# A change to a kernel

A Trainium2 kernel in raw Bass. Each change is traced through the code before it is run; then its result is given, and at the end why.

## The inputs

From the reference program:

~~~python
kernel_name = 'mk_decoder_postln_d1_seqx_r4_68b6b9'
~~~

The reference program's inputs, by name, type and shape:

~~~text
x: float32 [16, 112, 256]
ctx_1024: float32 [16, 375, 256]
L0_attn_ln0_w: float32 [256]
L0_attn_ln0_b: float32 [256]
L0_attn_ln1_w: float32 [4, 256]
L0_attn_ln1_b: float32 [4, 256]
L0_attn_ln2_w: float32 [4, 256]
L0_attn_ln2_b: float32 [4, 256]
L0_attn_time_decay: float32 [4, 256]
L0_attn_time_first: float32 [4, 256]
L0_attn_tmk: float32 [4, 256]
L0_attn_tmv: float32 [4, 256]
L0_attn_tmr: float32 [4, 256]
L0_attn_Wk: float32 [4, 256, 256]
L0_attn_Wv: float32 [4, 256, 256]
L0_attn_Wr: float32 [4, 256, 256]
L0_attn_Wo: float32 [4, 256, 256]
L0_attn_cmk: float32 [4, 256]
L0_attn_cmr: float32 [4, 256]
L0_attn_Wck: float32 [4, 1024, 256]
L0_attn_Wcv: float32 [4, 256, 1024]
L0_attn_Wcr: float32 [4, 256, 256]
L0_xattn_Wq: float32 [256, 256]
L0_xattn_bq: float32 [256]
L0_xattn_Wk: float32 [256, 256]
L0_xattn_bk: float32 [256]
L0_xattn_Wv: float32 [256, 256]
L0_xattn_bv: float32 [256]
L0_xattn_Wp: float32 [256, 256]
L0_xattn_bp: float32 [256]
L0_ffn_w_router: float32 [256, 8]
L0_ffn_w_gating: float32 [256, 8]
L0_ffn_w_gate: float32 [8, 256, 1024]
L0_ffn_w_up: float32 [8, 256, 1024]
L0_ffn_w_down: float32 [8, 1024, 256]
~~~

## The kernel

This version passes the check below. Parts that the changes do not touch are left out, as marked.

~~~python
from contextlib import ExitStack
import concourse.bass as bass
from concourse import mybir
from concourse.alu_op_type import AluOpType as ALU
FP32 = mybir.dt.float32
F32R = mybir.dt.float32r
ACT = mybir.ActivationFunctionType
AX = mybir.AxisListType
P = 128
B, T, C = 16, 112, 256
L, F = 4, 1024
CB = C // P
G = 4
GROUPS = B // G
STEPS = L * GROUPS
T1 = T + 1
EPS = 1e-5
NEVER = -1e38
# ... lines 19 to 25 stand in the diff
S = 375
STILES = 3
ST = S // STILES
CG = 2
H, D = 16, 16
E = 8
FB = F // P // 2
WH = 2 * CB * FB * P + FB * C
GATE_TEMP = 0.1
N = B * T
TILES = N // P
# ... lines 37 to 46 left out
def logits_out(act, out, g, tiles):
    act.activation(g["logit"][:, :, tiles.start:tiles.stop, :].rearrange("p w k e -> p k w e"),
                   out[:, 0:len(tiles) * 2 * E].rearrange("p (k w e) -> p k w e", w=2, e=E), ACT.Copy)\
# ... lines 50 to 61 left out
def load_context(engine, io, ct, ct_in, j):
    engine.dma_start(ct[j % 2], io["ctx_t"][:, :, j * CG * S:(j + 1) * CG * S]).then_inc(ct_in[j % 2], 16)
def rwkv_phase(nc, g, io):
    ctx = ExitStack()
    with ctx:
        def sb(name, shape, dt=FP32):
            return ctx.enter_context(nc.sbuf_tensor(name, shape, dt))
        def sem(name):
            return ctx.enter_context(nc.semaphore(name))
        x = g["x"]
        ident = g["ident"]
# ... lines 73 to 80 stand in the diff
        xn = {1: sb("xn1", [T, G, C]), 2: sb("xn2", [T, G, C])}
        st = {k: sb(f"st{k}", [T, G // 2, 6]) for k in (0, 1, 2)}
        moments = {k: st[k][:].rearrange("p i (e n) -> p (i e) n", n=3) for k in (0, 1, 2)}
        mean = {k: moments[k][:, :, 1] for k in (0, 1, 2)}
        m2 = {k: moments[k][:, :, 2] for k in (0, 1, 2)}
        lnv = {k: sb(f"lnv{k}", [T, G]) for k in (0, 1, 2)}
# ... lines 87 to 96 stand in the diff
        pp = sb("pp", [P, CB, G, T1])
# ... lines 98 to 118 stand in the diff
        lnlog = {k: sem(f"lnlog{k}") for k in (0, 1, 2)}
        lny0 = {k: sem(f"lny0{k}") for k in (0, 1, 2)}
# ... lines 121 to 127 stand in the diff
        arg_ready, side_ready, exp_ready = sem("arg_ready"), sem("side_ready"), sem("exp_ready")
        den_ready, num_ready, denlog, rec_ready = sem("den_ready"), sem("num_ready"), sem("denlog"), sem("rec_ready")
        wkv_ready = sem("wkv_ready")
        wo_done = sem("wo_done")
        ck_done, relu_done, square_done = sem("ck_done"), sem("relu_done"), sem("square_done")
        kfh_ready, kfl_ready = sem("kfh_ready"), sem("kfl_ready")
        cr_done, cth_ready = sem("cr_done"), sem("cth_ready")
        cv_done, cq_done, x_done = sem("cv_done"), sem("cq_done"), sem("x_done")
        dve_step = sem("dve_step")
        KVR = (1, 2, 0)
        HIDDEN = (1, 0, 2, 1)
        def valid(m):
            return 0 <= m < STEPS
# ... lines 141 to 150 left out
            pool.wait_ge(const_set, 10)
            pool.memset(reset[:, :, 0:1], 2 * NEVER).then_inc(const_set, 1)
            pool.affine_select(out=ident[:], in_=ident[:], compare_op=ALU.not_equal, fill=1.0, base=0,
                               pattern=[[-1, P]], channel_multiplier=1).then_inc(const_set, 1)
        @block.sync
        def _(sp):
            xv = io["x"].rearrange("b t c -> t b c")
            for c in range(GROUPS):
                sp.dma_start(x[:, c * G:(c + 1) * G, :], xv[:, c * G:(c + 1) * G, :]).then_inc(x_in[c], 16)
                if c == 0:
                    sp.dma_start(ln0w[:], io["ln0_w"].partition_broadcast(T)).then_inc(params_in, 16)
# ... lines 162 to 176 stand in the diff
                    load_stage(l, "ck")
                for n, tile, used, per in uses:
# ... lines 179 to 186 stand in the diff
            sp.dma_start(g["wkv"][:], io["wkv"]).then_inc(g["wkv_in"], 16)
            load_context(sp, io, g["ct"], g["ct_in"], 0)
        @block.vector
        def _(dve):
            steps = [0]
            def did(ins):
                ins.then_inc(dve_step, 1)
                steps[0] += 1
                return steps[0]
            def after(n):
                dve.wait_ge(dve_step, n)
            def chunk(m):
                c = m % GROUPS
                return x[:, c * G:(c + 1) * G, :]
            def param(m, b, name):
                return prm[:, m // GROUPS, b, PRM[name]:PRM[name] + 1]
            def stats(k, xc):
                for i in range(G // 2):
                    dve.bn_stats(st[k][:, i, :], xc[:, 2 * i:2 * i + 2, :].rearrange("p g c -> p c g"))\
                        .then_inc(lnstat[k], 1)
            def rsqrt(k, m):
                dve.wait_ge(lny0[k], m + 1)
# ... lines 209 to 232 stand in the diff
                after(n)
                after(did(dve.tensor_tensor(xc, xc, ln0b[:].unsqueeze(1).broadcast_to([T, G, C]), ALU.add)))
            def difference(k, m):
                n = 0
                if m:
                    dve.wait_ge(*((kvr_done, 3 * m) if k == 1 else (cr_done, m)))
                if k == 2:
                    dve.wait_ge(mix1_ready, 6 * min(m + 3, STEPS))
                if k == 1:
                    dve.wait_ge(h_ready[1], CB * (m + 1))
                    return did(dve.tensor_tensor(tokens(diff), at(h[1], 1), at(h[1], 0), ALU.subtract))
                for b in range(CB):
                    dve.wait_ge(h_ready[k], CB * m + b + 1)
                    n = did(dve.tensor_tensor(diff[:, b], h[k][:, b, :, 1:T1], h[k][:, b, :, 0:T], ALU.subtract))
                return n
            def mix(k, m, names, params, done, n):
                after(n)
                for name, mu in zip(names, params):
                    for b in range(CB):
                        dve.scalar_tensor_tensor(mixed[name][:, b], diff[:, b], param(m, b, mu),
                                                 h[k][:, b, :, 0:T], ALU.mult, ALU.add).then_inc(done, 1)
# ... lines 254 to 259 left out
            def wkv_arguments(m):
# ... lines 261 to 269 left out
                dve.tensor_tensor(tokens(dp), at(pp, 0), at(pp, 1), ALU.subtract).then_inc(arg_ready, 1)
                dve.tensor_tensor(tokens(dk), at(kp, 1), at(pp, 1), ALU.subtract).then_inc(arg_ready, 1)
                for b in range(CB):
                    dve.scalar_tensor_tensor(du[:, b], kp[:, b, :, 1:T1], param(m, b, "u"),
                                             pp[:, b, :, 0:T], ALU.add, ALU.subtract).then_inc(arg_ready, 1)
            def wkv_sums(m):
                dve.wait_ge(exp_ready, 4 * m + 3)
                did(dve.tensor_tensor_scan(flat(bb), flat(e1b), flat(e2b), 0.0, ALU.mult, ALU.add))
                dve.wait_ge(v_out, m + 1)
                n = did(dve.tensor_tensor(at(aa, 1), at(e2b, 1), tokens(v), ALU.mult))
                after(n)
                did(dve.tensor_tensor_scan(flat(aa), flat(e1b), flat(aa), 0.0, ALU.mult, ALU.add))
            def wkv_denominator(m):
                dve.wait_ge(exp_ready, 4 * m + 4)
# ... lines 284 to 289 stand in the diff
                after(n)
                dve.scalar_tensor_tensor(du[:], th[:], 1.0, du[:], ALU.add, ALU.mult).then_inc(num_ready, 1)
            def wkv_out(m):
                dve.wait_ge(rec_ready, m + 1)
                after(did(dve.tensor_tensor(tokens(dk), tokens(dp), at(e1b, 1), ALU.mult)))
                n = did(dve.scalar_tensor_tensor(tokens(dk), tokens(dk), 2.0, at(e1b, 1), ALU.subtract, ALU.mult))
                dve.wait_ge(num_ready, m + 1)
                after(n)
                dve.scalar_tensor_tensor(tokens(rw[m % 2]), tokens(rw[m % 2]), -0.5, tokens(dk), ALU.mult, ALU.mult)\
                    .then_inc(wkv_ready, 1)
            def add_wkv(m):
                xc = chunk(m)
                dve.wait_ge(wo_done, m + 1)
                return did(dve.tensor_tensor(xc.rearrange("p (i g) c -> p i (g c)", i=2),
                                             xc.rearrange("p (i g) c -> p i (g c)", i=2), pair[0][0:T], ALU.add))
            def low_ck(m):
                dve.wait_ge(ckh_ready, m + 1)
# ... lines 307 to 314 stand in the diff
                if count:
                    dve.wait_ge(used, count)
                dve.tensor_tensor(tile[:], stage[:, 0:tile.shape[1]], high[:], ALU.subtract).then_inc(wlo_ready, 1)
            def gate_channel(m):
                for i in range(2):
                    g2 = slice(2 * i, 2 * i + 2)
                    if i == 0:
                        dve.wait_ge(cth_ready, m + 1)
                    dve.wait_ge(cv_done, 2 * m + i + 1)
                    dve.scalar_tensor_tensor(cth[:, g2], cth[:, g2], 1.0,
                                             pair[3][0:T, i].rearrange("p (g c) -> p g c", c=C),
                                             ALU.add, ALU.mult).then_inc(cq_done, 1)
            def add_channel(m):
                xc = chunk(m)
                for i in range(2):
                    g2 = slice(2 * i, 2 * i + 2)
                    dve.wait_ge(cq_done, 2 * m + i + 1)
                    dve.scalar_tensor_tensor(xc[:, g2], cth[:, g2], 0.5, xc[:, g2], ALU.mult, ALU.add)\
# ... lines 333 to 339 left out
                dve.tensor_scalar(prm[:, :, :, p:p + 1], prm[:, :, :, p:p + 1], UNIT, None, ALU.mult).then_inc(w_ready, 1)
            dve.wait_ge(w_ready, 3)
            first_norm(0)
            for s in range(-3, STEPS + 1):
                if valid(s):
                    after(add_wkv(s))
                    stats(2, chunk(s))
                    if s % GROUPS == 0:
                        l = s // GROUPS
                        low_weights(2 * l, wckl, wckh, ck_done, 4 * GROUPS * l)
                if valid(s + 1):
# ... lines 351 to 357 stand in the diff
                if valid(s):
                    n = difference(2, s)
                    mix(2, s, ("cr",), ("cmr",), mix2_ready, n)
                if valid(s - 1):
                    gate_channel(s - 1)
                if valid(s):
                    mix(2, s, ("ck",), ("cmk",), mix2_ready, n)
                if valid(s + 1):
                    wkv_numerator(s + 1)
                if valid(s - 1):
# ... lines 368 to 370 left out
                if valid(s + 3):
                    if s + 3 >= GROUPS:
                        dve.wait_ge(x_done, 2 * (s + 3 - GROUPS + 1))
                    stats(1, chunk(s + 3))
                if valid(s + 1):
                    wkv_out(s + 1)
                if valid(s + 2):
                    wkv_arguments(s + 2)
                if valid(s) and s % GROUPS == 0:
                    l = s // GROUPS
                    low_weights(2 * l + 1, wcvl, wcvh, cv_done, 2 * GROUPS * l)
                if valid(s):
# ... lines 383 to 394 stand in the diff
        def _(act):
            def param(m, b, name):
                return prm[:, m // GROUPS, b, PRM[name]:PRM[name] + 1]
            def padded(t):
                return t.rearrange("p (g t) -> p g t", t=T)
            def rsqrt0(k, m):
                act.wait_ge(lnstat[k], G // 2 * (m + 1))
                act.activation(lnv[k][:], m2[k], ACT.Ln, bias=eps[0:T, :], scale=1.0 / C).then_inc(lnlog[k], 1)
                act.wait_ge(lnlog[k], m + 1)
                act.activation(y0[k][:], lnv[k][:], ACT.Exp, scale=-0.5).then_inc(lny0[k], 1)
            def norm_out(k, m, banks, w, b_):
                for b in range(CB):
# ... lines 407 to 419 stand in the diff
                               scale=scale).then_inc(done, 1)
            def high_ck(m):
                act.wait_ge(mix2_ready, 4 * m + 4)
# ... lines 423 to 443 stand in the diff
                    act.wait_ge(used, count)
                act.activation(tile[:], stage[:, 0:tile.shape[1]], ACT.Copy).then_inc(whi_ready, 1)
            def wkv_exp(m, what):
                act.wait_ge(arg_ready, 4 * m + (what + 1 if what < 2 else 4))
                if what == 0:
                    for b in range(CB):
                        act.activation(e1b[:, b, :, 1:T1], dp[:, b], ACT.Exp, bias=param(m, b, "w"))\
                            .then_inc(exp_ready, 1)
                elif what == 1:
                    act.activation(e2b[:, :, :, 1:T1], dk[:], ACT.Exp).then_inc(exp_ready, 1)
                else:
                    act.activation(eu[:], rw[m % 2][:], ACT.Relu, bias=most[:], scale=-1.0).then_inc(side_ready, 1)
                    act.wait_ge(side_ready, m + 1)
                    act.activation(eu[:], eu[:], ACT.Exp, bias=most[:], scale=-1.0).then_inc(exp_ready, 1)
            def reciprocal0(m):
# ... lines 459 to 461 left out
                act.activation(rec, lnden, ACT.Exp, scale=-1.0).then_inc(rec_ready, 1)
            def gate(m):
                act.wait_ge(cr_done, m + 1)
                if m:
                    act.wait_ge(x_done, 2 * m)
                act.activation(cth[:], pair[3][0:T].rearrange("p i (g c) -> p (i g) c", c=C), ACT.Tanh,
                               scale=0.5).then_inc(cth_ready, 1)
# ... lines 469 to 471 left out
            act.activation(prm[:, :, :, PRM["w"]:PRM["w"] + 1], prm[:, :, :, PRM["td"]:PRM["td"] + 1],
                           ACT.Exp).then_inc(wexp_done, 1)
            act.wait_ge(w_ready, 3)
            rsqrt0(0, 0)
            for s in range(-3, STEPS + 1):
                if valid(s) and s % GROUPS == 0:
                    l = s // GROUPS
                    high_weights(2 * l, wckh, ck_done, 4 * GROUPS * l)
                if valid(s + 1):
                    wkv_exp(s + 1, 2)
# ... lines 482 to 488 stand in the diff
                    norm_out(1, s + 2, pair[2], "ln1w", "ln1b")
                if valid(s):
                    norm_out(2, s, pair[0], "ln2w", "ln2b")
                if s < 0:
                    rsqrt0(1, s + 3)
                if valid(s + 2):
                    out(s + 2, 0, kp[:, :, :, 1:T1], k_out)
                if valid(s):
                    high_ck(s)
                if valid(s + 2):
# ... lines 499 to 518 left out
                if valid(s) and s % GROUPS == 0:
                    l = s // GROUPS
                    high_weights(2 * l + 1, wcvh, cv_done, 2 * GROUPS * l)
# ... lines 522 to 527 left out
        def _(pe):
            pe.wait_ge(const_set, 12)
            def turn(k, m, banks):
                pe.wait_ge(xn_ready[k], m + 1)
                for b in range(CB):
                    for i in range(G):
                        ins = pe.transpose(banks[:, b, i * T:(i + 1) * T], xn[k][:, i, b * P:(b + 1) * P],
                                           ident[0:T, 0:T])
                    ins.then_inc(turned[k], 1)
            def project(m, which, w, src, name):
                pe.wait_ge(w_in[name], 16 * (m // GROUPS + 1))
                for o in range(CB):
                    for b in range(CB):
                        if o == 0:
                            pe.wait_ge(mix1_ready, 6 * m + CB * which + b + 1)
                        ins = pe.matmul(pair[KVR[which]][:, o, 0:G * T], w[:, b, o * P:(o + 1) * P],
# ... lines 544 to 553 left out
            def hidden(m, j):
                banks = pair[HIDDEN[j]]
                for i in range(2):
                    n = 0
                    o = (2 * j + i) * P
                    for w, a in ((wckh, ckh), (wckl, ckh), (wckh, ckl)):
                        if i == 0 and j == 0 and a is ckl:
                            pe.wait_ge(ckl_ready, m + 1)
                        for b in range(CB):
                            ins = pe.matmul(banks[:, i, 0:G * T], w[:, b * F + o:b * F + o + P], a[:, b, :],
                                            start=n == 0, stop=n == 3 * CB - 1)
                            n += 1
                ins.then_inc(ck_done, 1)
# ... lines 567 to 584 stand in the diff
            for s in range(-3, STEPS + 1):
                m = s
                if valid(m):
                    pe.wait_ge(w_in["o"], 16 * (m // GROUPS + 1))
                    if m:
                        pe.wait_ge(relu_done, 4 * m - 2)
                    else:
                        pe.wait_ge(th_ready, 2)
                    tokens_out(pair[0], rw[m % 2], wo, wkv_ready, m, 1).then_inc(wo_done, 1)
# ... lines 594 to 600 stand in the diff
                if valid(m):
                    if m and s < 1:
                        pe.wait_ge(v_out, m)
                    turn(1, m, pair[2])
                m = s - 1
                if valid(m):
                    channel_out(m, (3,))
                m = s
                if valid(m):
                    turn(2, m, pair[0])
                m = s + 2
                if valid(m):
                    if m == 1:
                        pe.wait_ge(k_out, 1)
                    project(m, 0, wk, mixed["k"], "k")
                    project(m, 1, wv, mixed["v"], "v")
                    if m >= 2:
                        pe.wait_ge(h_ready[2], CB * (s + 1))
                    elif m:
                        pe.wait_ge(th_ready, 1)
                    project(m, 2, wr, mixed["r"], "r")
                m = s
                if valid(m):
                    pe.wait_ge(w_in["cr"], 16 * (m // GROUPS + 1))
                    if m:
                        pe.wait_ge(cq_done, 2 * m)
                    tokens_out(pair[3], mixed["cr"], wcr, mix2_ready, 4 * m, CB).then_inc(cr_done, 1)
# ... lines 628 to 638 left out
                    pe.wait_ge(relu_done, 4 * m + 1)
                    hidden(m, 3)
def attention_phase(nc, g, io):
    ctx = ExitStack()
    with ctx:
        def sb(name, shape, dt=FP32):
            return ctx.enter_context(nc.sbuf_tensor(name, shape, dt))
        def sem(name):
            return ctx.enter_context(nc.semaphore(name))
# ... lines 648 to 663 left out
        lnv, y0, yy, rstd = ({i: sb(f"{n}{i}", [T, G]) for i in (1, 2)} for n in ("alnv", "ay0", "ayy", "arstd"))
# ... lines 665 to 680 left out
        w_in = sem("aw_in")
# ... lines 682 to 690 left out
        dve_step = sem("adve_step")
# ... lines 692 to 710 left out
        def _(sp):
            xv = io["x"].rearrange("b t c -> t b c")
            def load_x(c):
                sp.dma_start(xin[c % 2][:], xv[:, c * G:(c + 1) * G, :]).then_inc(xin_in[c % 2], 16)
            sp.dma_start(bk[:], io["bk"].partition_broadcast(ST)).then_inc(b_in, 16)
            sp.dma_start(bv[:], io["bv"].partition_broadcast(P)).then_inc(b_in, 16)
            load_x(0)
            for tile, name in ((wq, "wq"), (wp, "wp")):
                sp.dma_start(tile[:], io[name]).then_inc(w_in, 16)
            for tile, name in ((bq, "bq"), (bp, "bp")):
                sp.dma_start(tile[:], io[name].partition_broadcast(T)).then_inc(w_in, 16)
            load_x(1)
            load_context(sp, io, ct, ct_in, 1)
            sp.dma_start(g["wrt"][:], io["wrt"]).then_inc(g["wrt_in"], 16)
            load_half(sp, g["raw"][0], io, 0, 0, g["raw_in"][0])
            for j in range(2, B // CG):
                sp.wait_ge(proj_done, CG * (j - 1))
                load_context(sp, io, ct, ct_in, j)
                if j * CG % G == 0 and j * CG // G >= 2:
                    c = j * CG // G
                    sp.wait_ge(sum_done, c - 1)
                    load_x(c)
            for c in range(GROUPS):
                sp.wait_ge(x2_ready, c + 1)
                sp.dma_start(io["x2"].rearrange("(s t) c -> t s c", t=T)[:, c * G:(c + 1) * G, :],
                             x[:, c * G:(c + 1) * G, :]).then_inc(g["x2_kept"], 16)
        @block.vector
        def _(dve):
            steps = [0]
            def did(ins):
                ins.then_inc(dve_step, 1)
                steps[0] += 1
                return steps[0]
            def after(n):
                dve.wait_ge(dve_step, n)
            def chunk(c):
                return x[:, c * G:(c + 1) * G, :]
# ... lines 748 to 753 left out
            def spread(t):
                return t[:].unsqueeze(2).broadcast_to([t.shape[0], t.shape[1], D])
# ... lines 756 to 770 left out
            def k_arguments(s):
# ... lines 772 to 781 left out
                dve.tensor_tensor(heads(ks), heads(ks), spread(top), ALU.subtract).then_inc(arg_ready, 1)
# ... lines 783 to 788 left out
            def stats(i, c):
                xc = chunk(c)
                for j in range(G):
                    n = did(dve.bn_stats(st[i][:, j, :], xc[:, j, :]))
                after(n)
                for j in range(G):
                    last = dve.bn_aggr(mv[i][:, j, :], st[i][:, j, :])
                    if j < G - 1:
                        did(last)
                last.then_inc(lnstat[i], 1)
            def normalise(i, c, done):
                xc = chunk(c)
                dve.wait_ge(lny0[i], c + 1)
                after(did(dve.tensor_tensor(yy[i][:], y0[i][:], y0[i][:], ALU.mult)))
                after(did(dve.scalar_tensor_tensor(yy[i][:], mv[i][:, :, 1], EPS, yy[i][:], ALU.add, ALU.mult)))
                after(did(dve.tensor_scalar(yy[i][:], yy[i][:], -0.5, 1.5, ALU.mult, ALU.add)))
                after(did(dve.tensor_tensor(rstd[i][:], yy[i][:], y0[i][:], ALU.mult)))
                for j in range(G):
                    last = dve.tensor_scalar(xc[:, j, :], xc[:, j, :], mv[i][:, j, 0:1], rstd[i][:, j:j + 1],
                                             ALU.subtract, ALU.mult)
                    if j < G - 1:
                        did(last)
                last.then_inc(done, 1)
            def add_input(c):
                dve.wait_ge(xin_in[c % 2], 16 * (c // 2 + 1))
                dve.tensor_tensor(chunk(c), chunk(c), xin[c % 2][:], ALU.add).then_inc(sum_done, 1)
                dve.wait_ge(sum_done, c + 1)
                stats(1, c)
            def q_arguments(c):
# ... lines 818 to 823 left out
                dve.tensor_tensor(heads(q), heads(q), spread(qtop), ALU.subtract).then_inc(qarg_ready, 1)
# ... lines 825 to 829 left out
            def attend(c):
                dve.wait_ge(rden_ready, c + 1)
                after(did(dve.tensor_tensor(den[:], den[:], rden[:], ALU.mult)))
                after(did(dve.scalar_tensor_tensor(den[:], den[:], 2.0, rden[:], ALU.subtract, ALU.mult)))
# ... lines 834 to 837 left out
                dve.tensor_tensor(ot[:], qt[c % 2][:], den[:], ALU.subtract).then_inc(ot_ready, 1)
            def add_attention(c):
# ... lines 840 to 842 left out
                after(did(dve.tensor_tensor(chunk(c), chunk(c), pj[:], ALU.add)))
                stats(2, c)
            def split_x2(c):
# ... lines 846 to 848 left out
                dve.tensor_tensor(g["xl"][:, :, cols], g["x2t"][:, :, cols], g["xh"][:, :, cols], ALU.subtract)\
                    .then_inc(g["xl_ready"], 1)
            def low_weights(j):
                dve.wait_ge(g["wh_ready"], j + 1)
                dve.tensor_tensor(part(g["wl"][0], j), part(g["raw"][0], j), part(g["wh"][0], j), ALU.subtract)\
# ... lines 854 to 859 left out
            dve.wait_ge(w_in, 64)
            for n in range(SLOTS):
# ... lines 862 to 866 left out
                if i == 0 and c1 is not None:
                    add_input(c1)
                if i == 2 and c1 is not None:
                    q_normalise(c1)
                if i == 3 and c2 is not None:
# ... lines 872 to 874 left out
                if i == 0 and c1 is not None:
                    normalise(1, c1, x1_ready)
                if i == 1 and c2 is not None:
                    attend(c2)
                if i == 1 and c1 is not None:
                    q_arguments(c1)
                if i == 3 and c2 is not None:
                    normalise(2, c2, x2_ready)
# ... lines 883 to 886 left out
        def _(act):
            def v_out(s):
# ... lines 889 to 891 left out
                act.activation(v[s % 2][:, :, :, 0:P], proj[0:ST, :, C:2 * C].rearrange("p t (b c) -> p t b c", b=CB),
                               ACT.Copy).then_inc(v_ready, 1)
            def sums_out(s):
# ... lines 895 to 897 left out
                act.activation(kc[:], kvp[:, P:2 * P + 2:P + 1], ACT.Copy).then_inc(kc_ready, 1)
            def rsqrt0(i, c):
                act.wait_ge(lnstat[i], c + 1)
                act.activation(lnv[i][:], mv[i][:, :, 1], ACT.Ln, bias=eps[0:T, :]).then_inc(lnlog[i], 1)
                act.wait_ge(lnlog[i], c + 1)
                act.activation(y0[i][:], lnv[i][:], ACT.Exp, scale=-0.5).then_inc(lny0[i], 1)
            def denominator_out(c):
# ... lines 905 to 908 left out
                act.activation(den[:], abanks[:, :, 0:G * T], ACT.Copy).then_inc(den_read, 1)
                act.wait_ge(den_read, 2 * c + 1)
                act.activation(rden[:], lnden[:], ACT.Exp, scale=-1.0).then_inc(rden_ready, 1)
            def x2_out(c):
                act.wait_ge(g["x2_turned"], CB * (c + 1))
                act.activation(g["x2t"][:, :, c * G * T:(c + 1) * G * T], qbanks[:, :, 0:G * T], ACT.Copy)\
                    .then_inc(g["x2t_ready"], 1)
            def high_weights(j):
                if j == 0:
                    act.wait_ge(g["raw_in"][0], 48)
                act.activation(part(g["wh"][0], j), part(g["raw"][0], j), ACT.Copy).then_inc(g["wh_ready"], 1)
# ... lines 920 to 922 left out
            for n in range(SLOTS):
# ... lines 924 to 929 left out
                if i == 0 and c1 is not None:
                    rsqrt0(1, c1)
                if i == 3 and c2 is not None:
                    rsqrt0(2, c2)
                if i == 3 and c1 is not None:
                    act.wait_ge(q_turned, CB * (c1 + 1))
                    act.activation(qt[c1 % 2][:], qbanks[:, :, 0:G * T], ACT.Copy).then_inc(qt_ready, 1)
                if n + 1 < B:
                    v_out(n + 1)
                if i == 1 and c1 is not None:
                    act.wait_ge(qarg_ready, c1 + 1)
                    act.activation(q[:], q[:], ACT.Exp).then_inc(qexp_ready, 1)
                if i == 0 and c2 is not None:
                    denominator_out(c2)
                if i == 0 and c1 is not None:
                    act.wait_ge(x1_turned, CB * (c1 + 1))
                    act.activation(xt[:], qbanks[:, :, 0:G * T], ACT.Copy).then_inc(xt_ready, 1)
# ... lines 947 to 952 left out
        def _(pe):
# ... lines 954 to 966 left out
            def turn(src, done):
                for b in range(CB):
                    for i in range(G):
                        ins = pe.transpose(qbanks[:, b, i * T:(i + 1) * T], src[:, i, b * P:(b + 1) * P], ident[0:T, 0:T])
                    ins.then_inc(done, 1)
            def tokens_out(banks, src, w, done):
# ... lines 973 to 976 left out
                ins.then_inc(done, 1)
            def by_heads(mat, c, done):
# ... lines 979 to 982 left out
                ins.then_inc(done, 1)
            pe.wait_ge(wkv_in, 16)
            project(0)
            pe.wait_ge(w_in, 64)
            for n in range(SLOTS):
                i, c1, c2 = stage(n)
                if i == 1 and c1 is not None:
                    pe.wait_ge(xt_ready, c1 + 1)
                    tokens_out(qbanks, xt, wq, q_done)
                if i == 1 and c2 is not None:
                    pe.wait_ge(den_read, 2 * (c2 + 1))
                    by_heads(kvbd, c2, num_done)
                if i == 2 and c2 is not None:
                    pe.wait_ge(ot_ready, c2 + 1)
                    tokens_out(abanks, ot, wp, pj_done)
                if i == 3 and c1 is not None:
# ... lines 999 to 1002 left out
                if i == 0 and c2 is not None:
# ... lines 1004 to 1017 left out
                if i == 0 and c1 is not None:
# ... lines 1019 to 1034 left out
def expert_phase(nc, g, io):
    ctx = ExitStack()
    with ctx:
        def sb(name, shape, dt=FP32):
            return ctx.enter_context(nc.sbuf_tensor(name, shape, dt))
        def sem(name):
            return ctx.enter_context(nc.semaphore(name))
# ... lines 1042 to 1054 left out
        lnv, y0, yy, rstd, shift = (sb(n, [P, TILES]) for n in ("flnv", "fy0", "fyy", "frstd", "fshift"))
# ... lines 1056 to 1065 left out
        lnstat, lnlog, lny0, shift_ready, out_ready, out_stored = (sem(n) for n in (
            "flnstat", "flnlog", "flny0", "fshift_ready", "out_ready", "out_stored"))
        dve_step = sem("fdve_step")
# ... lines 1069 to 1096 left out
        def _(sp):
            load_half(sp, raw[1], io, 0, 1, raw_in[1])
            with sp.Fori(1, E) as e:
                for h in range(2):
                    sp.wait_ge(wh_ready, SPLIT_E * e - SPLIT_E + 3 * h + 3)
                    sp.wait_ge(wl_ready, SPLIT_E * e - SPLIT_E + 3 * h + 3)
                    load_half(sp, raw[h], io, e, h, raw_in[h])
            sp.wait_ge(x2_kept, 16 * GROUPS)
            sp.dma_start(xk[:], io["x2"].rearrange("(k p) c -> p k c", p=P)).then_inc(xk_in, 16)
            for c in range(GROUPS):
                k = slice(tiles(c).start, tiles(c).stop)
                sp.wait_ge(out_ready, c + 1)
                sp.dma_start(io["out"].rearrange("b t c -> (b t) c").rearrange("(k p) c -> p k c", p=P)[:, k, :],
                             acc[:, k, :]).then_inc(out_stored, 16)
            sp.wait_ge(out_stored, 16 * GROUPS)
        @block.vector
        def _(dve):
            steps = [0]
            def did(ins):
                ins.then_inc(dve_step, 1)
                steps[0] += 1
                return steps[0]
            def after(n):
                dve.wait_ge(dve_step, n)
            def split_x(c):
# ... lines 1122 to 1124 left out
                dve.tensor_tensor(xl[:, :, cols], xt[:, :, cols], xh[:, :, cols], ALU.subtract).then_inc(xl_ready, 1)
            def low_weights(e, h, j):
                reached(dve, wh_ready, e * SPLIT_E + 3 * h + j + 1)
                reached(dve, down_done, e * DOWN_E + downs(h * GROUPS - GROUPS))
                dve.tensor_tensor(part(wl[h], j), part(raw[h], j), part(wh[h], j), ALU.subtract).then_inc(wl_ready, 1)
            def combine_weights():
# ... lines 1131 to 1135 left out
                dve.tensor_tensor(lf, lf, top[:].unsqueeze(2).broadcast_to([P, 2 * TILES, E]), ALU.subtract)\
# ... lines 1137 to 1156 left out
            def low_h(e, n):
# ... lines 1158 to 1160 left out
                dve.tensor_tensor(hl[t % 2][:, f, 0:w], hf[f % 2][:, 0:w], hh[t % 2][:, f, 0:w], ALU.subtract)\
# ... lines 1162 to 1190 left out
            def final_stats(c):
                k = tiles(c)
                xc = xk[:, k.start:k.stop, :]
                dve.wait_ge(xk_in, 16)
                dve.wait_ge(acc_done, (E - 1) * ACC_E + accs(STEPS_E - GROUPS + c) + len(k))
                after(did(dve.tensor_tensor(xc, xc, acc[:, k.start:k.stop, :], ALU.add)))
                for i in k:
                    last = did(dve.bn_stats(st[:, i, :], xk[:, i, :]))
                after(last)
                for i in k:
                    last = dve.bn_aggr(mv[:, i, :], st[:, i, :])
                    if i < k.stop - 1:
                        did(last)
                last.then_inc(lnstat, 1)
            def final_scale(c):
# ... lines 1206 to 1210 left out
                after(did(dve.tensor_tensor(rstd[:, k], yy[:, k], y0[:, k], ALU.mult)))
                dve.scalar_tensor_tensor(shift[:, k], mv[:, k, 0], -1.0, rstd[:, k], ALU.mult, ALU.mult)\
                    .then_inc(shift_ready, 1)
# ... lines 1214 to 1227 left out
        def _(act):
            def high_weights(e, h, j):
# ... lines 1230 to 1232 left out
                act.activation(part(wh[h], j), part(raw[h], j), ACT.Copy).then_inc(wh_ready, 1)
            def high_h(e, n):
# ... lines 1235 to 1239 left out
                act.activation(hh[t % 2][:, f, 0:w], hf[f % 2][:, 0:w], ACT.Copy).then_inc(hh_ready, 1)
# ... lines 1241 to 1255 left out
            act.activation(xt[:, :, (GROUPS - 1) * G * T:N], turned[:, :, 0:G * T], ACT.Copy).then_inc(xt_ready, 1)
# ... lines 1257 to 1265 left out
            def rsqrt0(c):
                k = slice(tiles(c).start, tiles(c).stop)
                act.wait_ge(lnstat, c + 1)
                act.activation(lnv[:, k], mv[:, k, 1], ACT.Ln, bias=eps[:]).then_inc(lnlog, 1)
                act.wait_ge(lnlog, c + 1)
                act.activation(y0[:, k], lnv[:, k], ACT.Exp, scale=-0.5).then_inc(lny0, 1)
            def final_norm(c):
                act.wait_ge(shift_ready, c + 1)
                for k in tiles(c):
                    ins = act.activation(acc[:, k, :], xk[:, k, :], ACT.Identity, bias=shift[:, k:k + 1],
                                         scale=rstd[:, k:k + 1])
# ... lines 1277 to 1333 left out
def build(nc, io):
    with ExitStack() as ctx:
        g = {
            "x": ctx.enter_context(nc.sbuf_tensor("x", [T, B, C], FP32)),
            "ident": ctx.enter_context(nc.sbuf_tensor("ident", [P, P], FP32)),
            "raw": [ctx.enter_context(nc.sbuf_tensor(f"raw{i}", [P, WH], FP32)) for i in range(2)],
# ... lines 1340 to 1346 left out
        g["stage"] = g["raw"][0][:, 0:CB * F]
# ... lines 1348 to 1351 left out
        g["xh"], g["xl"] = (ctx.enter_context(nc.sbuf_tensor(n, [P, CB, N], F32R)) for n in ("xh", "xl"))
        g["wh"], g["wl"] = ([ctx.enter_context(nc.sbuf_tensor(n, [P, WH], F32R))] for n in ("wh0", "wl0"))
        g["acc"] = ctx.enter_context(nc.sbuf_tensor("acc", [P, TILES, C], FP32))
        g["x2t"] = g["acc"][:].rearrange("p k c -> p (k c)").rearrange("p (b n) -> p b n", b=CB)
        g["wrt"] = ctx.enter_context(nc.sbuf_tensor("wrt", [P, CB, 2 * E], FP32))
        g["logit"] = ctx.enter_context(nc.sbuf_tensor("logit", [P, 2, TILES, E], FP32))
        attention_phase(nc, g, io)
        expert_phase(nc, g, io)
def lay_out(inputs):
    import numpy as np
    def rows(w):
        *lead, k, n = w.shape
# ... lines 1364 to 1366 left out
    for n, name in (("k", "Wk"), ("v", "Wv"), ("r", "Wr"), ("o", "Wo"), ("ck", "Wck"), ("cr", "Wcr"), ("cv", "Wcv")):
# ... lines 1368 to 1380 left out
def kernel(**inputs):
# ... lines 1382 to 1385 left out
    io = {n: nc.dram_tensor(f"in_{n}", a.shape, mybir.dt.from_np(a.dtype), kind="ExternalInput").ap()
# ... lines 1387 to 1392 left out
~~~

## The check

Each version is built for the chip and then run in the instruction-level simulator with its race detector on. The run must end, and the outputs must be finite and agree with the reference within bounds. A version can fail by a data race, a semaphore race, a deadlock, NaN or inf, wrong values, a read of memory that it has not written, or a refusal by the build. The simulator fills memory that was never written with NaN and refuses most reads of bytes that still belong to an earlier tile.

## Change 1, to the kernel above

~~~diff
--- before.py
+++ after.py
@@ -19,7 +19,7 @@
 MOST = 24.0
 UNIT = -0.5 / C
 LN_EXP, EXP_TANH = "natural_log_exp_and_others", "exp_and_others"
-SPLIT = 2
+FT = F // P
 NAMES = ["ln1w", "ln1b", "tmk", "tmv", "tmr", "td", "u", "ln2w", "ln2b", "cmk", "cmr", "w"]
 PRM = {n: i for i, n in enumerate(NAMES)}
 NPRM = len(NAMES)
@@ -73,8 +73,7 @@
         wk, wv, wr, wo, wcr = (sb(n, [P, CB, C]) for n in ("wk", "wv", "wr", "wo", "wcr"))
         stage = g["stage"]
         wckh, wckl = sb("wckh", [P, CB * F], F32R), sb("wckl", [P, CB * F], F32R)
-        wcvh, wcvl = sb("wcvh", [P, SPLIT * C], F32R), sb("wcvl", [P, SPLIT * C], F32R)
-        wcv = sb("wcv", [P, (F // P - SPLIT) * C])
+        wcvh, wcvl = sb("wcvh", [P, FT * C], F32R), sb("wcvl", [P, FT * C], F32R)
         prm = sb("prm", [P, L, CB, NPRM])
         ln0w, ln0b = sb("ln0w", [T, C]), sb("ln0b", [T, C])
         eps, most = sb("eps", [P, 1]), sb("most", [P, 1])
@@ -87,10 +86,9 @@
         y0 = {k: sb(f"y0{k}", [T, G]) for k in (0, 1, 2)}
         yy = {k: sb(f"yy{k}", [T, G]) for k in (0, 1, 2)}
         rstd = {k: sb(f"rstd{k}", [T, G]) for k in (0, 1, 2)}
-        shift = sb("shift", [T, G])
+        shift = {k: sb(f"shift{k}", [T, G]) for k in (1, 2)}
         h = {1: sb("h1", [P, CB, G, T1]), 2: sb("h2", [P, CB, G, T1])}
-        diff = sb("diff", [P, CB, G, T])
-        mixed = {n: sb("mix_" + n, [P, CB, G, T]) for n in ("k", "v", "r", "ck", "cr")}
+        mixed = {n: sb("mix_" + n, [P, CB, G, T]) for n in ("k", "v", "r", "cr")}
         kp = sb("kp", [P, CB, G, T1])
         v = sb("v", [P, CB, G, T])
         th = sb("th", [P, CB, G, T])
@@ -98,21 +96,28 @@
         reset = sb("reset", [P, G, T1])
         decay = sb("decay", [P, CB, G, T1])
         dp, dk = sb("dp", [P, CB, G, T]), sb("dk", [P, CB, G, T])
+        diff = dk
         rw = [sb(f"rw{i}", [P, CB, G, T]) for i in range(2)]
         eu = sb("eu", [P, CB, G, T])
         e1b, e2b = sb("e1b", [P, CB, G, T1]), sb("e2b", [P, CB, G, T1])
         lnden, rec = e2b[:, :, :, 1:T1], e1b[:, :, :, 1:T1]
         aa = sb("aa", [P, CB, G, T1])
         bb = sb("bb", [P, CB, G, T1])
-        ckh, ckl = sb("ckh", [P, CB, G * T], F32R), sb("ckl", [P, CB, G * T], F32R)
-        kf = [sb(f"kf{i}", [P, 2, G * T]) for i in range(4)]
-        kfh, kfl = sb("kfh", [P, SPLIT, G * T], F32R), sb("kfl", [P, SPLIT, G * T], F32R)
+        ckh = sb("ckh", [P, CB, G * T], F32R)
+        with nc.sbuf_tensor("mix_ck", [P, CB, G, T], FP32) as t:
+            mixed["ck"] = t
+        ckl = sb("ckl", [P, CB, G * T], F32R)
+        with nc.sbuf_tensor("kf", [P, FT, G * T], FP32) as t:
+            kf = [t[:, 2 * j:2 * j + 2] for j in range(FT // 2)]
+        t = sb("kfl", [P, FT, G * T], F32R)
+        kfl = [t[:, 2 * j:2 * j + 2] for j in range(FT // 2)]
+        kfh = sb("kfh", [P, FT, G * T], F32R)
         cth = sb("cth", [T, G, C])
         pair = [ctx.enter_context(nc.psum_tensor(f"pair{i}", [P, 2, 512], FP32)) for i in range(4)]
         params_in = sem("params_in")
         x_in = [sem(f"x_in{c}") for c in range(GROUPS)]
         wexp_done, w_ready = sem("wexp_done"), sem("w_ready")
-        w_in = {n: sem("w_in_" + n) for n in ("k", "v", "r", "o", "cr", "cv")}
+        w_in = {n: sem("w_in_" + n) for n in ("k", "v", "r", "o", "cr")}
         stage_in, whi_ready, wlo_ready = sem("stage_in"), sem("whi_ready"), sem("wlo_ready")
         const_set = sem("const_set")
         lnstat = {k: sem(f"lnstat{k}") for k in (0, 1, 2)}
@@ -121,7 +126,7 @@
         xn_ready = {k: sem(f"xn_ready{k}") for k in (1, 2)}
         turned = {k: sem(f"turned{k}") for k in (1, 2)}
         h_ready = {k: sem(f"h_ready{k}") for k in (1, 2)}
-        shift_ready = sem("shift_ready")
+        shift_ready = {k: sem(f"shift_ready{k}") for k in (1, 2)}
         mix1_ready, mix2_ready = sem("mix1_ready"), sem("mix2_ready")
         ckh_ready, ckl_ready = sem("ckh_ready"), sem("ckl_ready")
         kvr_done, k_out, v_out, th_ready = sem("kvr_done"), sem("k_out"), sem("v_out"), sem("th_ready")
@@ -162,15 +167,13 @@
                     sp.dma_start(ln0b[:], io["ln0_b"].partition_broadcast(T)).then_inc(params_in, 16)
                     sp.dma_start(prm[:, :, :, 0:NPRM - 1], io["prm"]).then_inc(params_in, 16)
             uses = (("k", wk, kvr_done, 3), ("v", wv, kvr_done, 3), ("r", wr, kvr_done, 3), ("o", wo, wo_done, 1),
-                    ("cr", wcr, cr_done, 1), ("cv", wcv, cv_done, 2))
+                    ("cr", wcr, cr_done, 1))
             def load_stage(l, name):
                 n = 2 * l + (name == "cv")
                 if n:
                     sp.wait_ge(whi_ready, n)
                     sp.wait_ge(wlo_ready, n)
                 w = io["w_" + name][l].rearrange("p b c -> p (b c)")
-                if name == "cv":
-                    w = w[:, 0:SPLIT * C]
                 sp.dma_start(stage[:, 0:w.shape[1]], w).then_inc(stage_in, 16)
             for l in range(STEPS // GROUPS):
                 if l:
@@ -179,8 +182,7 @@
                     if l:
                         sp.wait_ge(used, per * GROUPS * l)
                     w = io["w_" + n][l].rearrange("p b c -> p (b c)")
-                    t = tile if n == "cv" else tile[:].rearrange("p b c -> p (b c)")
-                    sp.dma_start(t[:, :], w[:, -t.shape[1]:]).then_inc(w_in[n], 16)
+                    sp.dma_start(tile[:].rearrange("p b c -> p (b c)"), w).then_inc(w_in[n], 16)
                     if l == 0 and n == "r":
                         load_stage(l, "ck")
                 load_stage(l, "cv")
@@ -209,24 +211,20 @@
                 after(did(dve.tensor_tensor(yy[k][:], y0[k][:], y0[k][:], ALU.mult)))
                 after(did(dve.scalar_tensor_tensor(yy[k][:], m2[k], C * EPS, yy[k][:], ALU.add, ALU.mult)))
                 after(did(dve.scalar_tensor_tensor(rstd[k][:], yy[k][:], -3.0 * C, y0[k][:], ALU.add, ALU.mult)))
-            def normalise(k, out, xc, done=None):
+            def normalise(k, xc):
                 for i in range(G):
-                    last = dve.tensor_scalar(out[:, i, :], xc[:, i, :], mean[k][:, i:i + 1], rstd[k][:, i:i + 1],
-                                             ALU.subtract, ALU.mult)
-                    if i < G - 1 or done is None:
-                        n = did(last)
-                if done is not None:
-                    last.then_inc(done, 1)
+                    n = did(dve.tensor_scalar(xc[:, i, :], xc[:, i, :], mean[k][:, i:i + 1], rstd[k][:, i:i + 1],
+                                              ALU.subtract, ALU.mult))
                 return n
-            def set_shift(m):
-                dve.scalar_tensor_tensor(shift[:], mean[1], -1.0, rstd[1][:], ALU.mult, ALU.mult)\
-                    .then_inc(shift_ready, 1)
+            def set_shift(k):
+                dve.scalar_tensor_tensor(shift[k][:], mean[k], -1.0, rstd[k][:], ALU.mult, ALU.mult)\
+                    .then_inc(shift_ready[k], 1)
             def first_norm(m):
                 xc = chunk(m)
                 dve.wait_ge(x_in[m], 16)
                 stats(0, xc)
                 rsqrt(0, m)
-                after(normalise(0, xc, xc))
+                after(normalise(0, xc))
                 dve.wait_ge(params_in, 48)
                 n = did(dve.scalar_tensor_tensor(xc, xc, UNIT, ln0w[:].unsqueeze(1).broadcast_to([T, G, C]),
                                                  ALU.mult, ALU.mult))
@@ -284,6 +282,9 @@
                 dve.tensor_tensor(tokens(dp), tokens(eu), at(bb, 0), ALU.add).then_inc(den_ready, 1)
             def wkv_numerator(m):
                 du = rw[m % 2]
+                dve.wait_ge(mix1_ready, 6 * min(m + 2, STEPS))
+                if m:
+                    dve.wait_ge(mix2_ready, 4 * m)
                 after(did(dve.tensor_tensor(tokens(dk), tokens(eu), tokens(v), ALU.mult)))
                 n = did(dve.tensor_tensor(tokens(du), tokens(dk), at(aa, 0), ALU.add))
                 dve.wait_ge(th_ready, m + 1)
@@ -307,8 +308,8 @@
                 dve.tensor_tensor(ckl[:], mixed["ck"][:].rearrange("p b g t -> p b (g t)"), ckh[:], ALU.subtract)\
                     .then_inc(ckl_ready, 1)
             def low_kf(m, j):
-                dve.wait_ge(kfh_ready, SPLIT // 2 * m + j + 1)
-                dve.tensor_tensor(kfl[:, 2 * j:2 * j + 2], kf[j][:], kfh[:, 2 * j:2 * j + 2], ALU.subtract)\
+                dve.wait_ge(kfh_ready, FT // 2 * m + j + 1)
+                dve.tensor_tensor(kfl[j], kf[j], kfh[:, 2 * j:2 * j + 2], ALU.subtract)\
                     .then_inc(kfl_ready, 1)
             def low_weights(n, tile, high, used, count):
                 dve.wait_ge(whi_ready, n + 1)
@@ -351,7 +352,7 @@
                     wkv_denominator(s + 1)
                 if valid(s):
                     rsqrt(2, s)
-                    normalise(2, xn[2], chunk(s), xn_ready[2])
+                    set_shift(2)
                 if valid(s + 2):
                     n = difference(1, s + 2)
                     mix(1, s + 2, ("k", "v", "r"), ("tmk", "tmv", "tmr"), mix1_ready, n)
@@ -383,12 +384,14 @@
                     low_kf(s, 0)
                 if valid(s + 3):
                     rsqrt(1, s + 3)
-                    set_shift(s + 3)
-                if valid(s):
-                    for j in range(1, SPLIT // 2):
-                        low_kf(s, j)
+                    set_shift(1)
+                if valid(s):
+                    low_kf(s, 1)
                 if valid(s + 2):
                     wkv_sums(s + 2)
+                if valid(s):
+                    low_kf(s, 2)
+                    low_kf(s, 3)
                 if s + 4 < GROUPS:
                     first_norm(s + 4)
         @block.scalar
@@ -407,13 +410,13 @@
                     act.wait_ge(turned[k], CB * m + b + 1)
                     act.activation(h[k][:, b, :, 1:T1], padded(banks[:, b, 0:G * T]), ACT.Identity,
                                    bias=param(m, b, b_), scale=param(m, b, w)).then_inc(h_ready[k], 1)
-            def normalise1(m):
-                act.wait_ge(shift_ready, m + 1)
+            def normalise(k, m):
+                act.wait_ge(shift_ready[k], m + 1)
                 xc = x[:, (m % GROUPS) * G:(m % GROUPS + 1) * G, :]
                 for i in range(G):
-                    ins = act.activation(xn[1][:, i, :], xc[:, i, :], ACT.Identity, bias=shift[:, i:i + 1],
-                                         scale=rstd[1][:, i:i + 1])
-                ins.then_inc(xn_ready[1], 1)
+                    ins = act.activation(xn[k][:, i, :], xc[:, i, :], ACT.Identity, bias=shift[k][:, i:i + 1],
+                                         scale=rstd[k][:, i:i + 1])
+                ins.then_inc(xn_ready[k], 1)
             def out(m, which, dst, done, func=ACT.Copy, scale=1.0):
                 act.wait_ge(kvr_done, 3 * m + which + 1)
                 act.activation(dst, pair[KVR[which]][:, :, 0:G * T].rearrange("p b (g t) -> p b g t", t=T), func,
@@ -423,21 +426,14 @@
                 act.activation(ckh[:], mixed["ck"][:].rearrange("p b g t -> p b (g t)"), ACT.Copy).then_inc(ckh_ready, 1)
             def hidden(m, j):
                 act.wait_ge(ck_done, 4 * m + j + 1)
-                split = 2 * j < SPLIT
-                if m and split:
-                    act.wait_ge(kfl_ready, SPLIT // 2 * (m - 1) + j + 1)
-                if m and not split:
+                if m and j == 0:
                     act.wait_ge(cv_done, 2 * m)
                 t = kf[j]
-                act.activation(t[:], pair[HIDDEN[j]][:, :, 0:G * T], ACT.Relu).then_inc(relu_done, 1)
+                act.activation(t, pair[HIDDEN[j]][:, :, 0:G * T], ACT.Relu).then_inc(relu_done, 1)
                 act.wait_ge(relu_done, 4 * m + j + 1)
-                act.activation(t[:], t[:], ACT.Square).then_inc(square_done, 1)
-                if not split:
-                    return
+                act.activation(t, t, ACT.Square).then_inc(square_done, 1)
                 act.wait_ge(square_done, 4 * m + j + 1)
-                if m and j == 0:
-                    act.wait_ge(cv_done, 2 * m)
-                act.activation(kfh[:, 2 * j:2 * j + 2], t[:], ACT.Copy).then_inc(kfh_ready, 1)
+                act.activation(kfh[:, 2 * j:2 * j + 2], t, ACT.Copy).then_inc(kfh_ready, 1)
             def high_weights(n, tile, used, count):
                 act.wait_ge(stage_in, 16 * (n + 1))
                 if count:
@@ -482,7 +478,9 @@
                 if valid(s):
                     rsqrt0(2, s)
                 if valid(s + 2):
-                    normalise1(s + 2)
+                    normalise(1, s + 2)
+                if valid(s):
+                    normalise(2, s)
                 if valid(s + 1):
                     reciprocal0(s + 1)
                 if valid(s + 2):
@@ -567,18 +565,14 @@
             def channel_out(m, sequences):
                 for i in sequences:
                     n = 0
-                    for j in range(F // P):
-                        if i == 0 and j % 2 == 0 and j < SPLIT:
-                            pe.wait_ge(kfl_ready, SPLIT // 2 * m + j // 2 + 1)
-                        elif i == 0 and j % 2 == 0:
-                            pe.wait_ge(square_done, 4 * m + j // 2 + 1)
-                        if j < SPLIT:
-                            parts = [(a[:, j], w[:, j * C:(j + 1) * C]) for a, w in ((kfh, wcvh), (kfh, wcvl), (kfl, wcvh))]
-                        else:
-                            parts = [(kf[j // 2][:, j % 2], wcv[:, (j - SPLIT) * C:(j - SPLIT + 1) * C])]
+                    for j in range(FT):
+                        if i == 0 and j % 2 == 0:
+                            pe.wait_ge(kfl_ready, FT // 2 * m + j // 2 + 1)
+                        parts = [(a, w[:, j * C:(j + 1) * C])
+                                 for a, w in ((kfh[:, j], wcvh), (kfh[:, j], wcvl), (kfl[j // 2][:, j % 2], wcvh))]
                         for a, w in parts:
                             ins = pe.matmul(pair[3][0:T, i // 2, (i % 2) * C:(i % 2 + 1) * C], a[:, i * T:(i + 1) * T],
-                                            w, start=n == 0, stop=j == F // P - 1)
+                                            w, start=n == 0, stop=n == 3 * FT - 1)
                             n += 1
                     if i % 2:
                         ins.then_inc(cv_done, 1)
@@ -594,7 +588,6 @@
                 m = s - 1
                 if valid(m):
                     pe.wait_ge(wlo_ready, 2 * (m // GROUPS) + 2)
-                    pe.wait_ge(w_in["cv"], 16 * (m // GROUPS + 1))
                     pe.wait_ge(cth_ready, m + 1)
                     channel_out(m, (0, 1, 2))
                 m = s + 2
~~~

### Trace

1. Hunks in diff order.
- `SPLIT` goes, `FT = F // P` = 8 comes.
- `wcvh, wcvl` grow to 8*C columns; `wcv` goes.
- `shift` becomes a dict for 1 and 2; `diff` and the separate `mix_ck` go.
- `diff = dk`; `mix_ck` is released before `ckl` is allocated; `kf` is released before `kfl`; `kfh` has 8 blocks.
- `w_in["cv"]` goes; `shift_ready` becomes a dict.
- SP loads the whole cv matrix into `stage` and nothing into `wcv`.
- DVE `normalise` serves only LN0; `set_shift(k)`.
- `wkv_numerator` gains two waits; `low_kf` covers four pairs, at new places.
- ACT `normalise(k, m)` now also writes `xn[2]`; `hidden` always writes `kfh`.
- PE `channel_out` uses three products for every j and drops one wait.

2. Is `dk` free when `difference(1, s+2)` writes it? The last content is dk(s+1) from `wkv_arguments`, read by ACT `wkv_exp(m, 1)`. That exp is the third increment of `exp_ready` for m (two for `what == 0`, one for `what == 1`). `wkv_sums(s+1)` waited for `4 * m + 3` at the end of the previous step. dk is next needed in `wkv_numerator`, which writes it anew. `wkv_denominator` between them touches `dp`, `eu`, `bb` only. Ordered.

3. Do the mixes finish reading before the numerator overwrites dk? For m = 0 (s = -1), mix1 has run for 0 and 1, giving 12 = 6*min(2, 16). For m = 5 (s = 4), mix1 ran through 6, giving 42 = 6*7, and mix2 through 4, giving 20 = 4*5. For m = 15 (s = 14), 6*min(17, 16) = 96 and mix2 60. All counts come from earlier DVE instructions, so nothing hangs. `difference(2, s)` waits for `6 * min(m + 3, STEPS)`, which covers the mix1 readers.

4. At s = -2 no numerator runs, yet `wkv_arguments(0)` writes dk after `mix(1, 0)`. What orders these? dk is computed from `pp`, a result of the same function, whose producing lines 261-269 are left out. A wait on a later DVE instruction covers the mixes, since the Trainium skill's TensorE page calls DVE strict FIFO. The printed lines show no failure here.

5. Are the `mix_ck` / `ckl` bytes reused safely? Both have 2*448*4 = 3584 bytes and start at the same released point. `low_ck` reads mix_ck and writes ckl at equal addresses, one element over itself, after `ckh_ready`, so ACT's read is over. The next mix_ck(s) write comes after `gate_channel(s - 1)`, which waits for `cv_done` at least 2(s-1)+1. PE issued `hidden(s-1, 0..3)` before that `channel_out`, and matmuls complete in program order, so all reads of ckl(s-1) are done. ckh also falls under this, as `high_ck` waits for `mix2_ready` 4m+4.

6. `kf` / `kfl`: each is 8*448*4 = 14336 bytes. ACT writes relu, square, then kfh; `low_kf` waits for `FT // 2 * m + j + 1` = 4m+j+1 and overwrites kf[j] in place. For m = 1, j = 0, ACT waits for `cv_done` 2, which is the fourth sequence of m = 0, after every reader of kfh and kfl. j = 1..3 follow in ACT order. In m = 0 nothing is stale.

7. Does the moved `low_kf` close a circle? `low_kf(s, 1)` precedes `wkv_sums(s + 2)`. It needs ACT `hidden(s, 1)`, which needs `ck_done`, thus ckh and ckl, both issued earlier. ACT's exps for s+2 need only `arg_ready`, also earlier. `low_kf(s, 3)` needs PE `hidden(s, 3)`, gated by `relu_done` 4m+1 and by no later DVE work. The exact ACT placement of these calls is left out; no printed dependency runs back to `wkv_sums(s + 2)`.

8. `channel_out`: i = 0 waits 4m+1 to 4m+4 on `kfl_ready`; kfl implies kfh. n runs 0..23 within each sequence, and `3 * FT - 1` = 23 marks the last. Sequences in one bank run one after another, so a later start does not hurt a finished sum. Shapes: a is [128, 112], w is [128, 256], both F32R.

9. cv weights: stage is 2048 wide and the cv load is 2048. The retained `wlo_ready` wait of 2l+2 implies whi and stage_in. Overwriting waits for `cv_done` 8l. No printed line still uses `w_in["cv"]`.

10. Is xn[2] correct on ACT? x*rstd - mean*rstd has the same scale as the old (x-mean)*rstd, so the UNIT factor still fits. `add_wkv` is waited for before the stats. The rewrite of xn[2] follows `norm_out(2, s-1)`, which waited for `turned[2]`. rstd[2] and shift[2] are rewritten only after `lny0[2]` of the next m, issued by ACT after this read. ACT waits for `shift_ready[2]` after issuing `wkv_exp(s+1, 2)`, which DVE needs first for the denominator. No circle. `add_channel(s)` changes x far later, behind turned, h, mix and cv_done.

11. Space. Growth: 12288 - 6144 (weights), -3584 (diff), -3584 (ckl sharing), +7168 (kf group), +16: about 6160 bytes. The phase's printed tensors add up thus: nine of 3616 = 32544, reset 1808, thirteen of 3584 = 46592, kfl and kfh 28672, xn and cth 12288, weights 43008, small ones about 2808. Together that is 167720. With x 16384, ident 512 and raw 24576 the sum is 209192 of the about 208 KiB that the Trainium skill's SBUF page leaves after the DMA scratch. `g["wkv"]` and `g["ct"]` are made in lines left out, and a separate 4096 for wkv would bring 213288. So the total cannot be formed, and a refusal remains the main open risk.

12. Weighing: every new alias is covered by a printed wait. The riskiest access is the write of mix_ck over ckl, closed by `dve.wait_ge(cv_done, 2 * m + i + 1)` in `gate_channel`. No ordering or value fault was found. The forecast is a pass, with the space limit as the remaining doubt.

Verdict before the run: it passes the check (chance of passing: 75 in 100).

### Result

The version passed the check. It also gave the right result on a Trainium2 chip.

## Why change 1 passed

A near version failed with a data race:

~~~text
RaceCondition: Single-core race (core 0)
WRITE(dk) without proper synchronization with prior op READ(dk) which is DVE instruction #72, but this WRITE is only synchronized with DVE instructions through #67.
Prior Instruction I-258 : DVE TensorScalarPtr out=[dt.float32@mix_r_set:[[896, 128], [1, 448]]] in=[dt.float32@dk_set:[[896, 128], [1, 448]], dt.float32@prm_set+4:[[96, 128], [1, 1]], dt.float32@h1_set:[[904, 128], [113, 4], [1, 112]]] op0=AluOpType.mult reverse0=False op1=AluOpType.add reverse1=False apply_transpose=False is_tensor_scalar_addr=False is_scalar_tensor_tensor=True is_tensor_tensor_scan=False negate_second_output=False  update:S[mix1_ready]++1
[cut]
~~~

From that version to this one:

~~~diff
--- before.py
+++ after.py
@@ -283,4 +283,7 @@
             def wkv_numerator(m):
                 du = rw[m % 2]
+                dve.wait_ge(mix1_ready, 6 * min(m + 2, STEPS))
+                if m:
+                    dve.wait_ge(mix2_ready, 4 * m)
                 after(did(dve.tensor_tensor(tokens(dk), tokens(eu), tokens(v), ALU.mult)))
                 n = did(dve.tensor_tensor(tokens(du), tokens(dk), at(aa, 0), ALU.add))
~~~

The change sets `diff = dk`, so the mixes now read the bytes that `wkv_numerator` overwrites with `dve.tensor_tensor(tokens(dk), tokens(eu), tokens(v), ALU.mult)`. Between the last mixes and that write the vector queue is in order, but the check wants a semaphore wait, and the mixes signal only `mix1_ready` and `mix2_ready`, never `dve_step`. The near version lacked exactly the two waits shown. Its message names the read I-258, a mix into `mix_r` from `dk`, DVE instruction #72, while the write was synchronised only through #67. The message does not print the writing instruction; it is likely the numerator's product, since only waits before it differ.

With `dve.wait_ge(mix1_ready, 6 * min(m + 2, STEPS))` the numerator waits for every mix1 issued: 12 at m = 0, 42 at m = 5, 96 at m = 15. `dve.wait_ge(mix2_ready, 4 * m)` covers the mix2 readers. `wkv_arguments(s + 2)` stands after the numerator and inherits the order; for `wkv_arguments(0)` no numerator has run, and its own waits are left out. The rule, that program order on the vector queue alone does not order a write after a read, comes from the message.

The trace in hindsight. The forecast was right. Step 3 decided it: 12, 42, 20, 96 and 60 recount correctly, though it did not present the alias as the main risk.

Step 12, "every new alias is covered by a printed wait": step 4 itself found the waits before the `dk` write of `wkv_arguments(0)` among left-out lines. Its "riskiest access", `mix_ck` over `ckl`, is not the one that the near run broke; that was `dk` under the mixes.

Steps 4, 7 and 11 rested partly on left-out lines. The result settles their doubts: no race there, no circle, and the build found space. Step 11's 167720, 209192 and 6160 recount correctly.

To carry over. When a scratch tensor becomes an alias of another on the same engine, list the readers of the old name and check that each later writer waits on the semaphore those readers increment or on a later compute instruction of that engine, or stands behind such a wait or an explicit drain, for the first, middle and last trip; program order on the vector queue did not satisfy the race detector here.
